# A change to a kernel

A Trainium2 kernel in Tile. Each change is traced through the code before it is run; then its result is given, and at the end why.

## The inputs

From the reference program:

~~~python
kernel_name = 'mk_gnn_ffn_d4_gnn_r16_d9afd5'
~~~

The reference program's inputs, by name, type and shape:

~~~text
x: float32 [625, 512]
src: int32 [20000]
dst: int32 [20000]
edge_type_32: int32 [20000]
edge_weight: float32 [20000]
edge_weight1: float32 [20000, 1]
L0_gnn_weight: float32 [8, 512, 512]
L0_gnn_bias: float32 [512]
L0_ffn_Wg: float32 [512, 16]
L0_ffn_bg: float32 [16]
L0_ffn_We: float32 [16, 512, 512]
L0_ffn_be: float32 [16, 512]
L1_gnn_W_conv: float32 [512, 128]
L1_gnn_b_conv: float32 [128]
L1_gnn_W_lin: float32 [128, 512]
L1_gnn_b_lin: float32 [512]
L1_ffn_gate_weight: float32 [1, 512, 8]
L1_ffn_experts: float32 [8, 512, 512]
L2_gnn_bases: float32 [8, 512, 512]
L2_gnn_w_comp: float32 [32, 8]
L2_gnn_h_bias: float32 [512]
L2_ffn_W_ih: float32 [4, 2048, 512]
L2_ffn_W_hh: float32 [4, 2048, 512]
L2_ffn_b_ih: float32 [4, 2048]
L2_ffn_b_hh: float32 [4, 2048]
L2_ffn_W_sel: float32 [4, 1536]
L2_ffn_b_sel: float32 [4]
L3_gnn_W1: float32 [512, 1024]
L3_gnn_att_src1: float32 [4, 256]
L3_gnn_att_dst1: float32 [4, 256]
L3_gnn_b1: float32 [1024]
L3_gnn_W2: float32 [1024, 1024]
L3_gnn_att_src2: float32 [4, 256]
L3_gnn_att_dst2: float32 [4, 256]
L3_gnn_b2: float32 [1024]
L3_gnn_fcW: float32 [1024, 512]
L3_gnn_fcb: float32 [512]
L3_ffn_r_w1: float32 [512, 128]
L3_ffn_r_b1: float32 [128]
L3_ffn_r_w2: float32 [128, 3]
L3_ffn_r_b2: float32 [3]
L3_ffn_wq0: float32 [512, 512]
L3_ffn_wk0: float32 [512, 512]
L3_ffn_wv0: float32 [512, 512]
L3_ffn_wo0: float32 [512, 512]
L3_ffn_wq1: float32 [512, 512]
L3_ffn_wk1: float32 [512, 256]
L3_ffn_wv1: float32 [512, 256]
L3_ffn_wo1: float32 [512, 512]
L3_ffn_wq2: float32 [512, 512]
L3_ffn_wk2: float32 [512, 64]
L3_ffn_wv2: float32 [512, 64]
L3_ffn_wo2: float32 [512, 512]
~~~

## The kernel

This version passes the check below. Parts that the changes do not touch are left out, as marked.

~~~python
from contextlib import ExitStack
import concourse.bass as bass
import concourse.tile as tile
from concourse import mybir
from concourse._compat import with_exitstack
from concourse.masks import make_identity
F32 = mybir.dt.float32
F16 = mybir.dt.float16
BF16 = mybir.dt.bfloat16
I32 = mybir.dt.int32
U32 = mybir.dt.uint32
AF = mybir.ActivationFunctionType
ALU = mybir.AluOpType
AX = mybir.AxisListType
PSUM = bass.MemoryType.PSUM
DRAM = bass.MemoryType.DRAM
N = 625
D = 512
E = 20000
P = 125
NT = N // P
DC = D // 128
EC = E // P
SPLIT = ((0, 512), (512, N))
class _Kernel:
    def __init__(self, tc, a, out):
        self.tc, self.nc, self.a, self.out = tc, tc.nc, a, out
    def row_bcast(self, ap, n, parts=P):
        return bass.AP(tensor=ap.tensor, offset=ap.offset, ap=[[0, parts], [1, n]])
    def layer_norm(self, pool):
        nc, x = self.nc, self.x
        st = pool.tile([P, NT, 6], F32, name="ln_st")
        mv = pool.tile([P, NT, 2], F32, name="ln_mv")
        rs = pool.tile([P, NT], F32, name="ln_rs")
        xn = pool.tile([P, NT, D], F32, name="ln_x")
# ... lines 36 to 46 left out
    def transpose_nodes(self, src, dst, psum):
        nc = self.nc
        for t in range(NT):
            ps = psum.tile([128, DC, P], F32, name="tr_ps")
            for c in range(DC):
                nc.tensor.transpose(ps[:, c, :], src[:, t, c * 128 : (c + 1) * 128], self.ident[:P, :P])
            nc.vector.tensor_copy(dst[:, :, t * P : (t + 1) * P], ps)
    def setup(self, ctx):
        tc, nc, a = self.tc, self.nc, self.a
        const = self.const = ctx.enter_context(tc.tile_pool(name="const", bufs=1))
        self.dram = ctx.enter_context(tc.tile_pool(name="dram", bufs=1, space=DRAM))
        self.x = const.tile([P, NT, D], F32, name="x")
        nc.sync.dma_start(self.x, a["x"].rearrange("(t p) c -> p t c", p=P))
        self.ident = const.tile([128, 128], F32, name="ident")
        make_identity(nc, self.ident)
        self.eps = const.tile([P, 1], F32, name="eps")
        nc.vector.memset(self.eps, 1e-5)
        self.ones = const.tile([128, 128], F32, name="ones")
        nc.vector.memset(self.ones, 1.0)
        self.iota = const.tile([P, N], F16, name="iota")
        nc.gpsimd.iota(self.iota, pattern=[[1, N]], base=0, channel_multiplier=0,
                       allow_small_or_imprecise_dtypes=True)
        self.node = const.tile([P, NT], F32, name="node")
# ... lines 70 to 72 left out
    def graph(self):
        tc, nc, a, const = self.tc, self.nc, self.a, self.const
        def edges(name, key, dtype):
            e = const.tile([P, EC], dtype, name=name)
            nc.sync.dma_start(e, a[key].rearrange("(p c) -> p c", p=P))
            return e
# ... lines 79 to 83 left out
        self.src = const.tile([P, EC], F32, name="src_f")
        self.dst = const.tile([P, EC], F32, name="dst_f")
        nc.vector.tensor_copy(self.src, self.src_i)
        nc.vector.tensor_copy(self.dst, dst_i)
        self.count = const.tile([P, NT, N], F32, name="count")
        self.deg_w = const.tile([P, NT], F32, name="deg_w")
        with tc.tile_pool(name="graph", bufs=1) as pool, tc.tile_pool(
            name="onehot", bufs=4
        ) as oh, tc.tile_pool(name="graph_ps", bufs=1, space=PSUM) as psum:
            w3 = pool.tile([P, EC, 3], BF16, name="w3")
            rest = pool.tile([P, EC], F32, name="w_rest")
# ... lines 95 to 99 left out
            R = N - 512
            main = [psum.tile([P, 512], F32, name=f"cnt{t}") for t in range(NT)]
            side = [psum.tile([P, 512], F32, name=f"cnt_side{i}") for i in range(2)]
# ... lines 103 to 106 left out
            for c in range(EC):
                s1 = oh.tile([P, N], BF16, name="src_1h")
                d1 = oh.tile([P, N], BF16, name="dst_1h")
# ... lines 110 to 123 left out
    def gather_sum(self, table, width, index, weight, finish):
        tc, nc = self.tc, self.nc
        with tc.tile_pool(name="gather", bufs=6) as gp, tc.tile_pool(
            name="wonehot", bufs=4
        ) as oh, tc.tile_pool(name="gather_ps", bufs=1, space=PSUM) as psum:
            acc = [psum.tile([P, 512], F32, name=f"acc{t}") for t in range(NT)]
            for c in range(EC):
                m = gp.tile([P, width], F32, name="msg")
                nc.gpsimd.indirect_dma_start(
                    out=m, out_offset=None, in_=table,
                    in_offset=bass.IndirectOffsetOnAxis(ap=index[:, c : c + 1], axis=0),
                )
                w1 = oh.tile([P, N], F32, name="dst_w")
                nc.vector.tensor_scalar(w1, self.iota, self.dst[:, c : c + 1], weight[:, c : c + 1],
                                        op0=ALU.is_equal, op1=ALU.mult)
                for t in range(NT):
                    nc.tensor.matmul(acc[t][:, :width], w1[:, t * P : (t + 1) * P], m,
                                     start=c == 0, stop=c == EC - 1)
            for t in range(NT):
                finish(t, acc[t][:, :width])
    def bias_row(self, pool, key, name="bias"):
        b = pool.tile([P, D], F32, name=name)
        self.nc.sync.dma_start(b, self.row_bcast(self.a[key], D))
        return b
    def inv_sqrt(self, pool, deg, name):
        nc = self.nc
        shape = list(deg.shape)
        r = pool.tile(shape, F32, name=name)
        pos = pool.tile(shape, F32, name=name + "_pos")
        nc.vector.tensor_scalar(r, deg, 1e-30, None, op0=ALU.max)
        nc.scalar.activation(r, r, AF.Sqrt)
        nc.vector.reciprocal(r, r)
        nc.vector.tensor_scalar(pos, deg, 0.0, None, op0=ALU.is_gt)
        nc.vector.tensor_mul(r, r, pos)
        return r
    def store(self):
        self.nc.sync.dma_start(self.out.rearrange("(t p) c -> p t c", p=P), self.x)
    def l0_gnn(self):
        tc, nc, a, x = self.tc, self.nc, self.a, self.x
        K = 8
        with ExitStack() as ctx:
            pool = ctx.enter_context(tc.tile_pool(name="ch", bufs=1))
            wp = ctx.enter_context(tc.tile_pool(name="ch_w", bufs=2))
            tp = ctx.enter_context(tc.tile_pool(name="ch_t", bufs=3))
            xn = self.layer_norm(pool)
            bias = self.bias_row(pool, "L0_gnn_bias")
            lap = pool.tile([P, NT, N], F32, name="lap")
            with tc.tile_pool(name="ch_deg", bufs=1) as dp, tc.tile_pool(
                name="ch_deg_ps", bufs=1, space=PSUM
            ) as psum:
                col = psum.tile([P, NT], F32, name="deg_col")
                row = psum.tile([P, 1024], F32, name="deg_row")
# ... lines 176 to 191 left out
            psum = ctx.enter_context(tc.tile_pool(name="ch_ps", bufs=1, space=PSUM))
            acc = [psum.tile([P, D], F32, name=f"ch_acc{t}") for t in range(NT)]
            prev, cur = None, xn
            for k in range(K):
                w = wp.tile([128, DC, D], F32, name="ch_wk")
                nc.sync.dma_start(w, a["L0_gnn_weight"][k].rearrange("(c p) o -> p c o", p=128))
                if k:
                    nxt = tp.tile([P, NT, D], F32, name="ch_x")
                    for t in range(NT):
                        ps = psum.tile([P, D], F32, name="ch_l", bufs=2)
# ... lines 202 to 211 left out
                xT = wp.tile([128, DC, N], F32, name="ch_xT")
                for t in range(NT):
                    ps = psum.tile([128, DC, P], F32, name="ch_tr")
# ... lines 215 to 225 left out
    def l0_ffn(self):
        tc, nc, a, x = self.tc, self.nc, self.a, self.x
        NE = 16
        with tc.tile_pool(name="sw", bufs=1) as pool, tc.tile_pool(
            name="sw_ps", bufs=2, space=PSUM
        ) as psum, tc.tile_pool(name="sw_ps1", bufs=1, space=PSUM) as ps1:
            wg = pool.tile([128, DC, NE], F32, name="wg")
            nc.sync.dma_start(wg, a["L0_ffn_Wg"].rearrange("(c p) e -> p c e", p=128))
            bg = pool.tile([1, NE], F32, name="bg")
            nc.sync.dma_start(bg, a["L0_ffn_bg"].rearrange("(o e) -> o e", o=1))
            xn = self.layer_norm(pool)
            mean = pool.tile([128, DC], F32, name="mean")
            pm = ps1.tile([128, DC], F32, name="mean_ps")
# ... lines 239 to 243 left out
            pl = ps1.tile([1, NE], F32, name="gate_ps")
            for c in range(DC):
                nc.tensor.matmul(pl, mean[:, c : c + 1], wg[:, c, :], start=c == 0, stop=c == DC - 1)
            sc = pool.tile([1, NE], F32, name="scores")
            st = pool.tile([1, 4], F32, name="sm")
# ... lines 249 to 253 left out
            mx = pool.tile([1, 8], F32, name="mx")
            ix = pool.tile([1, 8], U32, name="ix")
            nc.vector.max_with_indices(mx, ix, sc)
            e = nc.sync.value_load(ix[0:1, 0:1], min_val=0, max_val=NE - 1)
            w = pool.tile([128, DC, D], F32, name="we")
# ... lines 259 to 261 left out
            b = pool.tile([1, D], F32, name="be")
            nc.sync.dma_start(b, a["L0_ffn_be"][bass.ds(e, 1), :])
            pg = ps1.tile([P, 1], F32, name="gate_col")
            nc.tensor.matmul(pg, self.ones[:1, :P], mx[:, 0:1], start=True, stop=True)
            gate = pool.tile([P, 1], F32, name="gate")
            nc.vector.tensor_copy(gate, pg)
            xT = pool.tile([128, DC, N], F32, name="xT")
            self.transpose_nodes(xn, xT, psum)
            for t in range(NT):
                ps = psum.tile([P, D], F32, name="y_ps")
# ... lines 272 to 277 left out
    def l1_gnn(self):
        tc, nc, a, x = self.tc, self.nc, self.a, self.x
        H = 128
        with tc.tile_pool(name="gc", bufs=1) as pool:
            wc = pool.tile([128, DC, H], F32, name="wc")
            nc.sync.dma_start(wc, a["L1_gnn_W_conv"].rearrange("(c p) h -> p c h", p=128))
            wl = pool.tile([H, D], F32, name="wl")
            nc.sync.dma_start(wl, a["L1_gnn_W_lin"])
            bc = pool.tile([P, H], F32, name="bc")
            nc.sync.dma_start(bc, self.row_bcast(a["L1_gnn_b_conv"], H))
            bias = self.bias_row(pool, "L1_gnn_b_lin")
            table = self.dram.tile([N, H], F32, name="conv_table")
            xn = self.layer_norm(pool)
            deg = pool.tile([P, NT], F32, name="deg")
            nc.vector.tensor_scalar_add(deg, self.deg_w, 1.0)
            dinv = self.inv_sqrt(pool, deg, "dinv")
            h = pool.tile([P, NT, H], F32, name="h")
            agg = pool.tile([P, NT, H], F32, name="agg")
            with tc.tile_pool(name="gc_ps", bufs=2, space=PSUM) as psum:
                xT = pool.tile([128, DC, N], F32, name="xT")
                self.transpose_nodes(xn, xT, psum)
                for t in range(NT):
                    ps = psum.tile([P, H], F32, name="h_ps")
# ... lines 301 to 304 left out
            nc.sync.dma_start(table.rearrange("(t p) h -> p t h", p=P), h)
            def finish(t, ps):
                nc.vector.tensor_add(agg[:, t, :], ps, h[:, t, :])
                nc.vector.scalar_tensor_tensor(agg[:, t, :], agg[:, t, :], dinv[:, t : t + 1], bc,
                                               op0=ALU.mult, op1=ALU.add)
            self.gather_sum(table, H, self.src_i, self.ew, finish)
            with tc.tile_pool(name="gc_ps2", bufs=2, space=PSUM) as psum, tc.tile_pool(
                name="gc2", bufs=2
            ) as p2:
                for t in range(NT):
                    pt = psum.tile([H, P], F32, name="aggT_ps")
                    nc.tensor.transpose(pt, agg[:, t, :], self.ident[:P, :P])
                    aT = p2.tile([H, P], F32, name="aggT")
                    nc.scalar.copy(aT, pt)
                    ps = psum.tile([P, D], F32, name="lin_ps")
# ... lines 320 to 322 left out
    def l1_ffn(self):
        tc, nc, a, x = self.tc, self.nc, self.a, self.x
        NE, ITERS = 8, 8
        M = N // NE
        with ExitStack() as ctx:
            pool = ctx.enter_context(tc.tile_pool(name="ec", bufs=1))
            p2 = ctx.enter_context(tc.tile_pool(name="ec2", bufs=2))
            psum = ctx.enter_context(tc.tile_pool(name="ec_ps", bufs=2, space=PSUM))
            gw = pool.tile([128, DC, NE], F32, name="gw")
            nc.sync.dma_start(gw, a["L1_ffn_gate_weight"].rearrange("h (c p) e -> p (h c) e", p=128))
            xn = self.layer_norm(pool)
            xT = pool.tile([128, DC, N], F32, name="xT")
            self.transpose_nodes(xn, xT, psum)
            g = pool.tile([P, NT, NE], F32, name="gates")
            for t in range(NT):
                ps = psum.tile([P, NE], F32, name="small_ps")
# ... lines 339 to 342 left out
            for _ in range(ITERS):
                ps = psum.tile([P, NE], F32, name="small_ps")
                for t in range(NT):
                    nc.tensor.matmul(ps, self.ones[:P, :P], g[:, t, :], start=t == 0, stop=t == NT - 1)
                rc = p2.tile([P, NE], F32, name="rc")
                nc.vector.reciprocal(rc, ps)
                nc.vector.tensor_mul(g, g, rc[:, None, :].to_broadcast([P, NT, NE]))
                rr = p2.tile([P, NT], F32, name="rr")
# ... lines 351 to 353 left out
            before = pool.tile([P, NT, N], BF16, name="before")
# ... lines 355 to 357 left out
            gt = pool.tile([P, NT, NE], F32, name="greater")
            eq = pool.tile([P, NT, NE], F32, name="equal")
            scratch = pool.tile([P, N], BF16, name="scratch")
            for e in range(NE):
                pr = psum.tile([P, 1024], F32, name="row_ps", bufs=1)
# ... lines 363 to 366 left out
                row = p2.tile([P, N], F32, name="row")
# ... lines 368 to 376 left out
            sel = pool.tile([P, NT, NE], F32, name="sel")
            nc.vector.tensor_scalar(sel, gt, float(M), None, op0=ALU.is_lt)
            free = pool.tile([P, NT, NE], F32, name="free")
# ... lines 380 to 384 left out
            for e in range(NE):
                w = p2.tile([128, DC, D], F32, name="expert")
                nc.sync.dma_start(w, a["L1_ffn_experts"][e].rearrange("(c p) o -> p c o", p=128))
                for t in range(NT):
                    ps = psum.tile([P, D], F32, name="y_ps")
# ... lines 390 to 392 left out
                    nc.vector.scalar_tensor_tensor(x[:, t, :], ps, sel[:, t, e : e + 1], x[:, t, :],
                                                   op0=ALU.mult, op1=ALU.add)
    def l2_gnn(self):
        tc, nc, a, x = self.tc, self.nc, self.a, self.x
        R, NB = 32, 8
        table = self.dram.tile([R * N, D], F32, name="rel_table")
        with tc.tile_pool(name="rg", bufs=1) as pool, tc.tile_pool(name="rg2", bufs=2) as p2:
            bases = pool.tile([128, NB, DC, D], F32, name="bases")
            for b in range(NB):
                nc.sync.dma_start(bases[:, b], a["L2_gnn_bases"][b].rearrange("(c p) o -> p c o", p=128))
            wc = pool.tile([128, R, NB], F32, name="w_comp")
# ... lines 404 to 407 left out
            with tc.tile_pool(name="rg_ps", bufs=2, space=PSUM) as psum:
                xn = self.layer_norm(pool)
                xT = pool.tile([128, DC, N], F32, name="xT")
                self.transpose_nodes(xn, xT, psum)
                for r in range(R):
                    w = p2.tile([128, DC, D], F32, name="w_rel")
                    nc.scalar.activation(w, bases[:, 0], AF.Copy, scale=wc[:, r, 0:1])
                    wf = w.rearrange("p c o -> p (c o)")
                    for b in range(1, NB):
                        nc.vector.scalar_tensor_tensor(
                            wf, bases[:, b].rearrange("p c o -> p (c o)"), wc[:, r, b : b + 1], wf,
                            op0=ALU.mult, op1=ALU.add,
                        )
                    h = p2.tile([P, NT, D], F32, name="h_rel")
                    for t in range(NT):
                        ps = psum.tile([P, D], F32, name="h_ps")
                        for c in range(DC):
                            nc.tensor.matmul(ps, xT[:, c, t * P : (t + 1) * P], w[:, c, :],
                                             start=c == 0, stop=c == DC - 1)
                        nc.scalar.copy(h[:, t, :], ps)
                    nc.sync.dma_start(
                        table[r * N : (r + 1) * N, :].rearrange("(t p) o -> p t o", p=P), h
                    )
        with tc.tile_pool(name="rs", bufs=1) as pool:
            bias = self.bias_row(pool, "L2_gnn_h_bias")
            row = pool.tile([P, EC], F32, name="row_f")
            idx = pool.tile([P, EC], I32, name="row_i")
            nc.vector.tensor_copy(row, self.type_i)
            nc.vector.scalar_tensor_tensor(row, row, float(N), self.src, op0=ALU.mult, op1=ALU.add)
            nc.vector.tensor_copy(idx, row)
            def finish(t, ps):
                nc.vector.tensor_add(x[:, t, :], x[:, t, :], bias)
                nc.vector.tensor_add(x[:, t, :], ps, x[:, t, :])
            self.gather_sum(table, D, idx, self.ew1, finish)
    def l2_ffn(self):
        tc, nc, a, x = self.tc, self.nc, self.a, self.x
        S, G, B = 4, 8192, 16
        with ExitStack() as ctx:
            wpool = ctx.enter_context(tc.tile_pool(name="whh", bufs=1))
            whh = wpool.tile([128, S, DC, DC, D], F32, name="whh")
            for s in range(S):
                nc.sync.dma_start(
                    whh[:, s].rearrange("p k j n -> p k (j n)"),
                    a["L2_ffn_W_hh"][s].rearrange("k p n -> p k n"),
                )
            wsel = wpool.tile([128, 3 * DC, S], F32, name="wsel")
            nc.sync.dma_start(wsel, a["L2_ffn_W_sel"].rearrange("(k p) s -> p k s", p=128))
            gx = self.dram.tile([N, G], F32, name="gx")
            hs = self.dram.tile([N, D], F32, name="hs")
            xl = self.dram.tile([N, S], F32, name="xl")
            with ExitStack() as gin:
                pool = gin.enter_context(tc.tile_pool(name="gin", bufs=1))
                psum = gin.enter_context(tc.tile_pool(name="gin_ps", bufs=2, space=PSUM))
                xT = pool.tile([128, DC, N], F32, name="xT")
                with tc.tile_pool(name="gin_ln", bufs=1) as lp:
                    self.transpose_nodes(self.layer_norm(lp), xT, psum)
                p2 = gin.enter_context(tc.tile_pool(name="gin2", bufs=2))
                bsel = pool.tile([P, S], F32, name="bsel")
                nc.sync.dma_start(bsel, self.row_bcast(a["L2_ffn_b_sel"], S))
                xls = pool.tile([P, NT, S], F32, name="xls")
                for t in range(NT):
                    ps = psum.tile([P, S], F32, name="xl_ps")
                    for k in range(DC):
                        nc.tensor.matmul(ps, xT[:, k, t * P : (t + 1) * P], wsel[:, 2 * DC + k, :],
                                         start=k == 0, stop=k == DC - 1)
                    nc.vector.tensor_add(xls[:, t, :], ps, bsel)
                nc.sync.dma_start(xl.rearrange("(t p) s -> p t s", p=P), xls)
                wih = a["L2_ffn_W_ih"].rearrange("(k p) g -> p k g", p=128)
                for c in range(G // D):
                    cs = slice(c * D, (c + 1) * D)
                    w = p2.tile([128, DC, D], F32, name="wih")
                    nc.sync.dma_start(w, wih[:, :, cs])
                    b1 = p2.tile([P, D], F32, name="bih")
                    b2 = p2.tile([P, D], F32, name="bhh")
                    nc.scalar.dma_start(b1, self.row_bcast(a["L2_ffn_b_ih"][cs], D))
                    nc.scalar.dma_start(b2, self.row_bcast(a["L2_ffn_b_hh"][cs], D))
                    nc.gpsimd.tensor_add(b1, b1, b2)
                    for t in range(NT):
                        ps = psum.tile([P, D], F32, name="gx_ps")
                        o = p2.tile([P, D], F32, name="gxo", bufs=4)
                        for k in range(DC):
                            nc.tensor.matmul(ps, xT[:, k, t * P : (t + 1) * P], w[:, k, :],
                                             start=k == 0, stop=k == DC - 1)
                        nc.vector.tensor_add(o, ps, b1)
                        nc.sync.dma_start(gx[t * P : (t + 1) * P, cs], o)
            st = ctx.enter_context(tc.tile_pool(name="cell", bufs=1))
            wk = ctx.enter_context(tc.tile_pool(name="cellw", bufs=2))
            psum = ctx.enter_context(tc.tile_pool(name="cell_ps", bufs=2, space=PSUM))
            cT = st.tile([DC, 128], F32, name="c_state")
            hcT = st.tile([128, 2 * DC], F32, name="hc_T")
            hz = st.tile([128, DC, DC * DC], F32, name="h_spread")
            lg = st.tile([1, 8], F32, name="logits")
            nc.vector.memset(hz, 0.0)
            nc.vector.memset(lg, -3.0e38)
            def cell(gates, h, first=False):
                sg = wk.tile([DC, 3, 128], F32, name="sg")
                tg = wk.tile([DC, 128], F32, name="tg")
                nc.scalar.activation(sg, gates[:, 0 : 3 * 128], AF.Sigmoid)
                nc.scalar.activation(tg, gates[:, 3 * 128 :], AF.Tanh)
                if first:
                    nc.vector.tensor_mul(cT, sg[:, 0, :], tg)
                else:
                    ig = wk.tile([DC, 128], F32, name="ig")
                    nc.vector.tensor_mul(cT, cT, sg[:, 1, :])
                    nc.vector.tensor_mul(ig, sg[:, 0, :], tg)
                    nc.vector.tensor_add(cT, cT, ig)
                tcn = wk.tile([DC, 128], F32, name="tcn")
                nc.scalar.activation(tcn, cT, AF.Tanh)
                nc.vector.tensor_mul(h, sg[:, 2, :], tcn)
                ps = psum.tile([128, 2 * DC], F32, name="hc_ps")
                nc.tensor.transpose(ps[:, DC:], cT, self.ident[:DC, :DC])
                nc.tensor.transpose(ps[:, :DC], h, self.ident[:DC, :DC])
                nc.vector.tensor_copy(hcT, ps)
                nc.vector.tensor_copy(
                    hz[:, :, 0 : DC * DC : DC + 1],
                    ps[:, :DC, None].to_broadcast([128, DC, DC]),
                )
            g0 = st.tile([DC, 2, 256], F32, name="g0")
            h0 = st.tile([DC, 128], F32, name="h0")
            nc.sync.dma_start(
                g0, gx[0, :].rearrange("(q j s n) -> s j q n", q=2, j=DC, s=S)[0]
            )
            cell(g0.rearrange("j q n -> j (q n)"), h0, first=True)
            nc.sync.dma_start(hs[0, :].rearrange("(j n) -> j n", j=DC), h0)
            gx_rows = gx.rearrange("t (r n) -> (t r) n", r=8)
            xl_flat = xl.rearrange("(o t) s -> o (t s)", o=1)
            with tc.For_i(0, (N - 1) // B) as i:
                gxb = wk.tile([128, S, 256], F32, name="gxb")
                nc.sync.dma_start(
                    gxb.rearrange("p s n -> p (s n)"), gx_rows[bass.ds(i * (8 * B) + 8, 8 * B), :]
                )
                xlb = wk.tile([1, B, S], F32, name="xlb")
                nc.sync.dma_start(
                    xlb.rearrange("o t s -> o (t s)"), xl_flat[:, bass.ds(i * (S * B) + S, S * B)]
                )
                hb = wk.tile([DC, B, 128], F32, name="hb")
                for t in range(B):
                    pl = psum.tile([1, S], F32, name="lg_ps")
                    for k in range(2 * DC):
                        nc.tensor.matmul(pl, hcT[:, k : k + 1], wsel[:, k, :],
                                         start=k == 0, stop=k == 2 * DC - 1)
                    nc.vector.tensor_add(lg[:, :S], pl, xlb[:, t, :])
                    mx = wk.tile([1, 8], F32, name="mx")
                    ix = wk.tile([1, 8], U32, name="ix")
                    nc.vector.max_with_indices(mx, ix, lg)
                    s = nc.tensor.value_load(ix[0:1, 0:1], min_val=0, max_val=S - 1)
                    pg = psum.tile([DC, D], F32, name="gate_ps")
                    for k in range(DC):
                        for j in range(DC):
                            nc.tensor.matmul(
                                pg, hz[:, k, j * DC : (j + 1) * DC],
                                whh[:, bass.ds(s, 1), k, j, :].rearrange("p o n -> p (o n)"),
                                start=k == 0 and j == 0, stop=False,
                            )
                    for q in range(2):
                        nc.tensor.matmul(
                            pg[:, q * 256 : (q + 1) * 256],
                            self.ident[:, t * 8 + q * DC : t * 8 + (q + 1) * DC],
                            gxb[:, bass.ds(s, 1), :].rearrange("p o n -> p (o n)"),
                            start=False, stop=q == 1,
                        )
                    cell(pg, hb[:, t, :])
                nc.sync.dma_start(
                    hs[bass.ds(i * B + 1, B), :].rearrange("t (j n) -> j t n", j=DC), hb
                )
            for t in range(NT):
                hsb = wk.tile([P, D], F32, name="hsb")
                nc.sync.dma_start(hsb, hs[t * P : (t + 1) * P, :])
                nc.vector.tensor_add(x[:, t, :], x[:, t, :], hsb)
    def l3_gnn(self):
        tc, nc, a, x = self.tc, self.nc, self.a, self.x
        HEADS, HID = 4, 256
        HC = HEADS * HID
        with ExitStack() as ctx:
            pool = ctx.enter_context(tc.tile_pool(name="ga", bufs=1))
            p2 = ctx.enter_context(tc.tile_pool(name="ga2", bufs=2))
            xn = self.layer_norm(pool)
            cnt = pool.tile([P, NT, N], F32, name="cnt_loops")
            neg = pool.tile([P, NT, N], F32, name="neg")
            for t in range(NT):
                nc.vector.scalar_tensor_tensor(cnt[:, t, :], self.iota, self.node[:, t : t + 1],
                                               self.count[:, t, :], op0=ALU.is_equal, op1=ALU.add)
                nc.vector.tensor_scalar(neg[:, t, :], cnt[:, t, :], 0.0, -1e30, op0=ALU.is_equal,
                                        op1=ALU.mult)
            fT = pool.tile([128, HC // 128, N], F32, name="fT")
            with tc.tile_pool(name="ga_tr", bufs=2, space=PSUM) as psum:
                self.transpose_nodes(xn, fT[:, :DC, :], psum)
            def layer(n, kc):
                h = pool.tile([P, NT, HC], F32, name="h")
                att = pool.tile([P, 2, HC], F32, name="att")
                nc.sync.dma_start(att[:, 0, :], self.row_bcast(a[f"L3_gnn_att_src{n}"], HC))
                nc.sync.dma_start(att[:, 1, :], self.row_bcast(a[f"L3_gnn_att_dst{n}"], HC))
                b = pool.tile([128, HC // 128], F32, name="b")
                nc.sync.dma_start(b, a[f"L3_gnn_b{n}"].rearrange("(c p) -> p c", p=128))
                al = pool.tile([P, 2, HEADS, NT], F32, name="al")
                scr = pool.tile([P, HID], F32, name="scr")
                wsrc = a[f"L3_gnn_W{n}"].rearrange("(c p) o -> p c o", p=128)
                with tc.tile_pool(name="ga_h", bufs=2, space=PSUM) as psum:
                    for lo in range(0, HC, 512):
                        w = p2.tile([128, 8, 512], F32, name="w")
                        nc.sync.dma_start(w[:, :kc], wsrc[:, :, lo : lo + 512])
                        for t in range(NT):
                            ps = psum.tile([P, 512], F32, name="h_ps")
                            for c in range(kc):
                                nc.tensor.matmul(ps, fT[:, c, t * P : (t + 1) * P], w[:, c, :],
                                                 start=c == 0, stop=c == kc - 1)
                            nc.scalar.copy(h[:, t, lo : lo + 512], ps)
                for t in range(NT):
                    for hd in range(HEADS):
                        for s in range(2):
                            cs = slice(hd * HID, (hd + 1) * HID)
                            nc.vector.scalar_tensor_tensor(
                                scr, h[:, t, cs], 1.0, att[:, s, cs], op0=ALU.mult, op1=ALU.mult,
                                accum_out=al[:, s, hd, t : t + 1],
                            )
                with tc.tile_pool(name="ga_ps", bufs=2, space=PSUM) as psum:
                    for hd in range(HEADS):
                        attention(h, al, b, hd, psum)
            def attention(h, al, b, hd, psum):
                pr = psum.tile([P, 1024], F32, name="blk_ps")
                for t in range(NT):
                    o = t * P if t < 4 else 512
                    nc.tensor.transpose(pr[:, o : o + P],
                                        al[:, 0, hd, t : t + 1].to_broadcast([P, P]),
                                        self.ident[:P, :P])
                row = p2.tile([P, N], F32, name="row")
                nc.scalar.copy(row[:, : 4 * P], pr[:, : 4 * P])
                nc.scalar.copy(row[:, 4 * P :], pr[:, 512 : 512 + P])
                m = p2.tile([P, NT], F32, name="m")
                sm = p2.tile([P, NT], F32, name="sm")
                ad = al[:, 1, hd, :]
                pT = p2.tile([P, NT, N], F32, name="pT", bufs=1)
                z = p2.tile([P, NT, N], F32, name="z", bufs=1)
# ... lines 641 to 657 left out
                for c in range(HID // 128):
                    cc = hd * (HID // 128) + c
                    ps = psum.tile([128, 1024], F32, name="o_ps")
# ... lines 661 to 668 left out
            with tc.tile_pool(name="ga_fc", bufs=2, space=PSUM) as psum:
                w = p2.tile([128, 8, 512], F32, name="w")
                nc.sync.dma_start(w, a["L3_gnn_fcW"].rearrange("(c p) o -> p c o", p=128))
                for t in range(NT):
                    ps = psum.tile([P, D], F32, name="fc_ps")
# ... lines 674 to 678 left out
    def transpose_square(self, src, dst, t, psum):
        nc = self.nc
        ps = psum.tile([P, 1024], F32, name="blk_ps")
        for k in range(NT):
            o = k * P if k < 4 else 512
            nc.tensor.transpose(ps[:, o : o + P], src[:, k * P : (k + 1) * P], self.ident[:P, :P])
        ts = slice(t * P, (t + 1) * P)
        nc.scalar.copy(dst[:, :4, ts], ps[:, : 4 * P].rearrange("p (k q) -> p k q", q=P))
        nc.vector.tensor_copy(dst[:, 4, ts], ps[:, 512 : 512 + P])
    def l3_ffn(self):
        tc, nc, a, x = self.tc, self.nc, self.a, self.x
        HEADS, DK, NO, RH = 8, 64, 3, 128
        with ExitStack() as ctx:
            pool = ctx.enter_context(tc.tile_pool(name="at", bufs=1))
            p2 = ctx.enter_context(tc.tile_pool(name="at2", bufs=2))
            r1 = pool.tile([128, DC, RH], F32, name="r1")
            nc.sync.dma_start(r1, a["L3_ffn_r_w1"].rearrange("(c p) h -> p c h", p=128))
            rb1 = pool.tile([RH, 1], F32, name="rb1")
            nc.sync.dma_start(rb1, a["L3_ffn_r_b1"].rearrange("(p o) -> p o", o=1))
            r2 = pool.tile([RH, NO], F32, name="r2")
            nc.sync.dma_start(r2, a["L3_ffn_r_w2"])
            rb2 = pool.tile([1, NO], F32, name="rb2")
            nc.sync.dma_start(rb2, a["L3_ffn_r_b2"].rearrange("(o e) -> o e", o=1))
            xn = self.layer_norm(pool)
            xT = pool.tile([128, DC, N], F32, name="xT")
            mean = pool.tile([128, DC], F32, name="mean")
            hid = pool.tile([RH, 1], F32, name="hid")
            sc = pool.tile([1, 8], F32, name="scores")
            st = pool.tile([1, 4], F32, name="sm")
            mx = pool.tile([1, 8], F32, name="mx")
            ix = pool.tile([1, 8], U32, name="ix")
            with tc.tile_pool(name="at_ps0", bufs=1, space=PSUM) as ps1:
                self.transpose_nodes(xn, xT, ps1)
                pm = ps1.tile([128, DC], F32, name="mean_ps")
# ... lines 713 to 717 left out
                ph = ps1.tile([RH, 1], F32, name="hid_ps")
# ... lines 719 to 721 left out
                pl = ps1.tile([1, NO], F32, name="lg_ps")
# ... lines 723 to 733 left out
            for name in ("wq", "wk", "wv", "wo"):
                w = pool.tile([128, DC, D], F32, name=name)
# ... lines 736 to 740 left out
            qT = pool.tile([128, DC, N], F32, name="qT")
            kT = pool.tile([128, DC, N], F32, name="kT")
            v = pool.tile([P, NT, D], F32, name="v")
            oT = pool.tile([128, DC, N], F32, name="oT")
            psum = ctx.enter_context(tc.tile_pool(name="at_ps", bufs=2, space=PSUM))
            for dst, w in ((qT, wq), (kT, wk)):
                for m in range(DC):
                    ps = psum.tile([128, 1024], F32, name="big_ps")
# ... lines 749 to 753 left out
            for t in range(NT):
                ps = psum.tile([P, 1024], F32, name="big_ps")
# ... lines 756 to 760 left out
            for hd in range(HEADS):
                rows, m = slice((hd % 2) * DK, (hd % 2 + 1) * DK), hd // 2
                pT = p2.tile([P, NT, N], F32, name="pT")
                for t in range(NT):
                    ps = psum.tile([P, 1024], F32, name="big_ps")
# ... lines 766 to 768 left out
                    sm = p2.tile([P, 4], F32, name="smx")
                    nc.vector.tensor_reduce(sm[:, 0:1], ps[:, :N], axis=AX.X, op=ALU.max)
                    nc.vector.tensor_scalar_mul(sm[:, 1:2], sm[:, 0:1], -scale)
                    p = p2.tile([P, N], F32, name="p")
# ... lines 773 to 777 left out
                ps = psum.tile([128, 1024], F32, name="big_ps")
# ... lines 779 to 783 left out
            for t in range(NT):
                ps = psum.tile([P, 1024], F32, name="big_ps")
# ... lines 786 to 789 left out
_STAGES = ("l0_gnn", "l0_ffn", "l1_gnn", "l1_ffn", "l2_gnn", "l2_ffn", "l3_gnn", "l3_ffn")
@with_exitstack
def kernel_body(ctx: ExitStack, tc, a, out):
    k = _Kernel(tc, a, out)
    k.setup(ctx)
    for stage in _STAGES:
        getattr(k, stage)()
    k.store()
def _layouts(a):
    import numpy as np
    a = {k: np.asarray(v) for k, v in a.items()}
# ... lines 801 to 810 left out
        sets = []
# ... lines 812 to 820 left out
def kernel(**inputs):
# ... lines 822 to 825 left out
    for name, v in _layouts(inputs).items():
        arrays[f"in_{name}"] = v
        aps[name] = nc.dram_tensor(
            f"in_{name}", v.shape, mybir.dt.from_np(v.dtype), kind="ExternalInput"
        ).ap()
    out = nc.dram_tensor("out", (N, D), F32, kind="ExternalOutput").ap()
# ... lines 832 to 836 left out
~~~

## The check

Each version is built for the chip and then run in the instruction-level simulator with its race detector on. The run must end, and the outputs must be finite and agree with the reference within bounds. A version can fail by a data race, a semaphore race, a deadlock, NaN or inf, wrong values, a read of memory that it has not written, or a refusal by the build. The simulator fills memory that was never written with NaN and refuses most reads of bytes that still belong to an earlier tile. Tile gives a tile its slot at its first write; tiles of one tag take their slots in the order in which the code first writes them, while other ready work may be reordered; a deadlock over slots is found when the kernel is built.

## Change 1, to the kernel above

~~~diff
--- before.py
+++ after.py
@@ -441,20 +441,32 @@
             self.gather_sum(table, D, idx, self.ew1, finish)
     def l2_ffn(self):
         tc, nc, a, x = self.tc, self.nc, self.a, self.x
-        S, G, B = 4, 8192, 16
+        S, G, ROW = 4, 8192, 2052
         with ExitStack() as ctx:
             wpool = ctx.enter_context(tc.tile_pool(name="whh", bufs=1))
             whh = wpool.tile([128, S, DC, DC, D], F32, name="whh")
             for s in range(S):
-                nc.sync.dma_start(
-                    whh[:, s].rearrange("p k j n -> p k (j n)"),
-                    a["L2_ffn_W_hh"][s].rearrange("k p n -> p k n"),
-                )
-            wsel = wpool.tile([128, 3 * DC, S], F32, name="wsel")
-            nc.sync.dma_start(wsel, a["L2_ffn_W_sel"].rearrange("(k p) s -> p k s", p=128))
-            gx = self.dram.tile([N, G], F32, name="gx")
+                for j in range(DC):
+                    rows = a["L2_ffn_W_hh"][s, j].rearrange("(b n) (j g) -> n b j g", n=32, g=D)
+                    for b in range(DC):
+                        nc.sync.dma_start(whh[32 * j : 32 * j + 32, s, b, :, 0:256], rows[:, b, :, 256:512])
+                        nc.sync.dma_start(whh[32 * j : 32 * j + 32, s, b, :, 256:512], rows[:, b, :, 0:256])
+            wsel = wpool.tile([128, DC, S], F32, name="wsel")
+            nc.sync.dma_start(
+                wsel, a["L2_ffn_W_sel"][2 * D : 3 * D, :].rearrange("(k p) s -> p k s", p=128)
+            )
+            wrep = wpool.tile([128, 2, 128], F32, name="wrep")
+            nc.vector.memset(wrep, 0.0)
+            wt = a["L2_ffn_W_sel"].tensor
+            for j in range(DC):
+                for v in range(2):
+                    nc.scalar.dma_start(
+                        wrep[32 * j : 32 * j + S, v, :],
+                        bass.AP(tensor=wt, offset=a["L2_ffn_W_sel"].offset + (v * D + j * 128) * S,
+                                ap=[[1, S], [S, 128]]),
+                    )
+            gxp = self.dram.tile([N, DC, 3, ROW], BF16, name="gxp")
             hs = self.dram.tile([N, D], F32, name="hs")
-            xl = self.dram.tile([N, S], F32, name="xl")
             with ExitStack() as gin:
                 pool = gin.enter_context(tc.tile_pool(name="gin", bufs=1))
                 psum = gin.enter_context(tc.tile_pool(name="gin_ps", bufs=2, space=PSUM))
@@ -464,17 +476,28 @@
                 p2 = gin.enter_context(tc.tile_pool(name="gin2", bufs=2))
                 bsel = pool.tile([P, S], F32, name="bsel")
                 nc.sync.dma_start(bsel, self.row_bcast(a["L2_ffn_b_sel"], S))
+                def summands(out, value, shape):
+                    rest = p2.tile([P] + shape, F32, name="rest_%d" % len(shape))
+                    nc.scalar.copy(out[:, 0], value)
+                    nc.gpsimd.tensor_sub(rest, value, out[:, 0])
+                    nc.scalar.copy(out[:, 1], rest)
+                    nc.vector.tensor_sub(out[:, 2], rest, out[:, 1])
                 xls = pool.tile([P, NT, S], F32, name="xls")
+                xl3 = pool.tile([P, 3, NT, S], BF16, name="xl3")
                 for t in range(NT):
                     ps = psum.tile([P, S], F32, name="xl_ps")
                     for k in range(DC):
-                        nc.tensor.matmul(ps, xT[:, k, t * P : (t + 1) * P], wsel[:, 2 * DC + k, :],
+                        nc.tensor.matmul(ps, xT[:, k, t * P : (t + 1) * P], wsel[:, k, :],
                                          start=k == 0, stop=k == DC - 1)
                     nc.vector.tensor_add(xls[:, t, :], ps, bsel)
-                nc.sync.dma_start(xl.rearrange("(t p) s -> p t s", p=P), xls)
+                summands(xl3, xls, [NT, S])
+                for t in range(NT):
+                    for j in range(DC):
+                        nc.scalar.dma_start(gxp[t * P : (t + 1) * P, j, :, 4 * D :], xl3[:, :, t, :])
                 wih = a["L2_ffn_W_ih"].rearrange("(k p) g -> p k g", p=128)
                 for c in range(G // D):
                     cs = slice(c * D, (c + 1) * D)
+                    off, j, s0 = (256, 0)[c // 8], c // 2 % 4, c % 2 * 2
                     w = p2.tile([128, DC, D], F32, name="wih")
                     nc.sync.dma_start(w, wih[:, :, cs])
                     b1 = p2.tile([P, D], F32, name="bih")
@@ -484,96 +507,145 @@
                     nc.gpsimd.tensor_add(b1, b1, b2)
                     for t in range(NT):
                         ps = psum.tile([P, D], F32, name="gx_ps")
-                        o = p2.tile([P, D], F32, name="gxo", bufs=4)
+                        o = p2.tile([P, D], F32, name="gxo")
+                        o3 = p2.tile([P, 3, D], BF16, name="gxo3")
                         for k in range(DC):
                             nc.tensor.matmul(ps, xT[:, k, t * P : (t + 1) * P], w[:, k, :],
                                              start=k == 0, stop=k == DC - 1)
                         nc.vector.tensor_add(o, ps, b1)
-                        nc.sync.dma_start(gx[t * P : (t + 1) * P, cs], o)
-            st = ctx.enter_context(tc.tile_pool(name="cell", bufs=1))
-            wk = ctx.enter_context(tc.tile_pool(name="cellw", bufs=2))
-            psum = ctx.enter_context(tc.tile_pool(name="cell_ps", bufs=2, space=PSUM))
-            cT = st.tile([DC, 128], F32, name="c_state")
-            hcT = st.tile([128, 2 * DC], F32, name="hc_T")
-            hz = st.tile([128, DC, DC * DC], F32, name="h_spread")
-            lg = st.tile([1, 8], F32, name="logits")
-            nc.vector.memset(hz, 0.0)
-            nc.vector.memset(lg, -3.0e38)
-            def cell(gates, h, first=False):
-                sg = wk.tile([DC, 3, 128], F32, name="sg")
-                tg = wk.tile([DC, 128], F32, name="tg")
-                nc.scalar.activation(sg, gates[:, 0 : 3 * 128], AF.Sigmoid)
-                nc.scalar.activation(tg, gates[:, 3 * 128 :], AF.Tanh)
-                if first:
-                    nc.vector.tensor_mul(cT, sg[:, 0, :], tg)
-                else:
-                    ig = wk.tile([DC, 128], F32, name="ig")
-                    nc.vector.tensor_mul(cT, cT, sg[:, 1, :])
-                    nc.vector.tensor_mul(ig, sg[:, 0, :], tg)
-                    nc.vector.tensor_add(cT, cT, ig)
-                tcn = wk.tile([DC, 128], F32, name="tcn")
-                nc.scalar.activation(tcn, cT, AF.Tanh)
-                nc.vector.tensor_mul(h, sg[:, 2, :], tcn)
-                ps = psum.tile([128, 2 * DC], F32, name="hc_ps")
-                nc.tensor.transpose(ps[:, DC:], cT, self.ident[:DC, :DC])
-                nc.tensor.transpose(ps[:, :DC], h, self.ident[:DC, :DC])
-                nc.vector.tensor_copy(hcT, ps)
-                nc.vector.tensor_copy(
-                    hz[:, :, 0 : DC * DC : DC + 1],
-                    ps[:, :DC, None].to_broadcast([128, DC, DC]),
-                )
-            g0 = st.tile([DC, 2, 256], F32, name="g0")
-            h0 = st.tile([DC, 128], F32, name="h0")
-            nc.sync.dma_start(
-                g0, gx[0, :].rearrange("(q j s n) -> s j q n", q=2, j=DC, s=S)[0]
-            )
-            cell(g0.rearrange("j q n -> j (q n)"), h0, first=True)
-            nc.sync.dma_start(hs[0, :].rearrange("(j n) -> j n", j=DC), h0)
-            gx_rows = gx.rearrange("t (r n) -> (t r) n", r=8)
-            xl_flat = xl.rearrange("(o t) s -> o (t s)", o=1)
-            with tc.For_i(0, (N - 1) // B) as i:
-                gxb = wk.tile([128, S, 256], F32, name="gxb")
-                nc.sync.dma_start(
-                    gxb.rearrange("p s n -> p (s n)"), gx_rows[bass.ds(i * (8 * B) + 8, 8 * B), :]
-                )
-                xlb = wk.tile([1, B, S], F32, name="xlb")
-                nc.sync.dma_start(
-                    xlb.rearrange("o t s -> o (t s)"), xl_flat[:, bass.ds(i * (S * B) + S, S * B)]
-                )
-                hb = wk.tile([DC, B, 128], F32, name="hb")
-                for t in range(B):
-                    pl = psum.tile([1, S], F32, name="lg_ps")
-                    for k in range(2 * DC):
-                        nc.tensor.matmul(pl, hcT[:, k : k + 1], wsel[:, k, :],
-                                         start=k == 0, stop=k == 2 * DC - 1)
-                    nc.vector.tensor_add(lg[:, :S], pl, xlb[:, t, :])
-                    mx = wk.tile([1, 8], F32, name="mx")
-                    ix = wk.tile([1, 8], U32, name="ix")
-                    nc.vector.max_with_indices(mx, ix, lg)
-                    s = nc.tensor.value_load(ix[0:1, 0:1], min_val=0, max_val=S - 1)
-                    pg = psum.tile([DC, D], F32, name="gate_ps")
-                    for k in range(DC):
-                        for j in range(DC):
-                            nc.tensor.matmul(
-                                pg, hz[:, k, j * DC : (j + 1) * DC],
-                                whh[:, bass.ds(s, 1), k, j, :].rearrange("p o n -> p (o n)"),
-                                start=k == 0 and j == 0, stop=False,
-                            )
-                    for q in range(2):
-                        nc.tensor.matmul(
-                            pg[:, q * 256 : (q + 1) * 256],
-                            self.ident[:, t * 8 + q * DC : t * 8 + (q + 1) * DC],
-                            gxb[:, bass.ds(s, 1), :].rearrange("p o n -> p (o n)"),
-                            start=False, stop=q == 1,
-                        )
-                    cell(pg, hb[:, t, :])
-                nc.sync.dma_start(
-                    hs[bass.ds(i * B + 1, B), :].rearrange("t (j n) -> j t n", j=DC), hb
-                )
+                        summands(o3, o, [D])
+                        for s in range(2):
+                            at = (s0 + s) * D + off
+                            nc.sync.dma_start(gxp[t * P : (t + 1) * P, j, :, at : at + 256],
+                                              o3[:, :, s * 256 : (s + 1) * 256])
+            self.recurrence(ctx, whh, wrep, gxp, hs)
+            pool = ctx.enter_context(tc.tile_pool(name="hsb", bufs=2))
             for t in range(NT):
-                hsb = wk.tile([P, D], F32, name="hsb")
+                hsb = pool.tile([P, D], F32, name="hsb")
                 nc.sync.dma_start(hsb, hs[t * P : (t + 1) * P, :])
                 nc.vector.tensor_add(x[:, t, :], x[:, t, :], hsb)
+    def recurrence(self, ctx, whh, wrep, gxp, hs):
+        tc, nc = self.tc, self.nc
+        S, ROW, HB = 4, 2052, 5
+        PE, DVE, ACT, SP = nc.tensor, nc.vector, nc.scalar, nc.sync
+        st = ctx.enter_context(tc.tile_pool(name="cell", bufs=1))
+        psum = ctx.enter_context(tc.tile_pool(name="cell_ps", bufs=1, space=PSUM))
+        f = lambda name, *shape: st.tile([128, *shape], F32, name=name)
+        c, cf, ig, so, tg, tcn, ow, hT = (f(n, 128) for n in ("c", "cf", "ig", "so", "tg", "tcn", "ow", "hT"))
+        sif, scr, pa, hb = f("sif", 256), f("scr", 2, 128), f("pa", 2), f("hb", 2 * HB, 128)
+        mx = st.tile([1, 8], F32, name="mx")
+        ix = st.tile([1, 8], U32, name="ix")
+        gs = st.tile([128, ROW], BF16, name="gs")
+        pick = st.tile([128, 128], BF16, name="pick")
+        quarter = f("quarter", DC)
+        three = st.tile([128, 1], BF16, name="three")
+        sets = f("sets", S)
+        A = psum.tile([128, D], F32, name="gate_a")
+        B = psum.tile([128, D], F32, name="gate_b")
+        lg = psum.tile([1, D], F32, name="logits")
+        nc.vector.tensor_reduce(
+            quarter, self.ident[:, : 3 * DC].rearrange("p (j q) -> p j q", q=3), axis=AX.X, op=ALU.add
+        )
+        nc.vector.tensor_copy(
+            pick.rearrange("p (j r) -> p j r", r=32), quarter[:, :, None].to_broadcast([128, DC, 32])
+        )
+        nc.vector.tensor_copy(three, quarter[:, 0:1])
+        nc.vector.tensor_reduce(
+            sets, self.ident.rearrange("p (j r) -> p r j", r=32)[:, :S, :], axis=AX.X, op=ALU.add
+        )
+        nc.vector.memset(gs, 0.0)
+        nc.vector.memset(c, 0.0)
+        nc.vector.memset(lg[:, :8], -3.0e38)
+        sem = lambda n: tc.alloc_semaphore("cell_" + n)
+        s_gx, s_free, s_a, s_b, s_lg, s_act, s_c, s_v, s_pc, s_ph, s_h, s_ix, s_t, s_out = (
+            sem(n) for n in "gx free a b lg act c v pc ph h ix t out".split()
+        )
+        def after(ins, s, value):
+            return ins.wait_op(s, value, "sem-ge")
+        def gates(s, wait=None):
+            for j in range(DC):
+                q = slice(32 * j, 32 * j + 32)
+                m = PE.matmul(A[q, :384], pick[:, q], gs[:, s * D + 128 : (s + 1) * D],
+                              start=True, stop=wait is None)
+            if wait is None:
+                m.then_inc(s_a)
+            for j in range(DC):
+                q = slice(32 * j, 32 * j + 32)
+                m = PE.matmul(B[q, :128], pick[:, q], gs[:, s * D : s * D + 128],
+                              start=True, stop=wait is None)
+            m.then_inc(s_free if wait else s_b)
+            if wait is None:
+                PE.drain().then_inc(s_free)
+                return
+            for out, lo, hi, done in ((A[:, :384], 128, D, s_a), (B[:, :128], 0, 128, s_b)):
+                for b in range(DC):
+                    for j in range(DC):
+                        m = PE.matmul(out[32 * j : 32 * j + 32], hT[:, 32 * b : 32 * b + 32],
+                                      whh[:, s, b, j, lo:hi], start=False, stop=b == DC - 1)
+                        if wait:
+                            wait(m)
+                            wait = None
+                m.then_inc(done)
+        with tc.tile_critical():
+            after(PE.nop(), s_gx, 16)
+            gates(0)
+            step, rows, picks = (PE.alloc_register("cell_" + n) for n in ("step", "rows", "picks"))
+            PE.reg_mov(step, 1)
+            PE.reg_mov(rows, 32)
+            PE.reg_mov(picks, 2)
+            with PE.Fori(0, N - 1):
+                after(PE.matmul(lg[:, :S], three, gs[:, S * D :], start=True, stop=False), s_gx, rows)
+                after(PE.matmul(lg[:, :S], pa[:, 0:1], sets, start=False, stop=False), s_pc, step)
+                after(PE.matmul(lg[:, :S], pa[:, 1:2], sets, start=False, stop=True), s_ph, step).then_inc(s_lg)
+                after(PE.reg_add(rows, rows, 16), s_ix, picks)
+                s = PE.value_load(ix[0:1, 0:1], min_val=0, max_val=S - 1)
+                for arm in PE.Switch(s, S):
+                    gates(arm, lambda m: after(m, s_t, step))
+                PE.reg_add(step, step, 1)
+                PE.reg_add(picks, picks, 2)
+            for t in range(N):
+                after(ACT.activation(sif, A[:, 128:384], AF.Sigmoid), s_a, t + 1).then_inc(s_act)
+                ACT.activation(tg, A[:, 0:128], AF.Tanh).then_inc(s_act)
+                after(ACT.activation(so, B[:, 0:128], AF.Sigmoid), s_b, t + 1).then_inc(s_act)
+                after(ACT.activation(tcn, c, AF.Tanh), s_c, t + 1).then_inc(s_act)
+            for t in range(N):
+                h = hb[:, t % (2 * HB), :]
+                after(DVE.tensor_mul(cf, sif[:, 128:256], c), s_act, 4 * t + 1).then_inc(s_v)
+                after(DVE.tensor_mul(ig, sif[:, 0:128], tg), s_act, 4 * t + 2).then_inc(s_v)
+                after(DVE.tensor_add(c, cf, ig), s_v, 3 * t + 2).then_inc(s_c)
+                if t < N - 1:
+                    after(
+                        DVE.scalar_tensor_tensor(scr[:, 0], c, 1.0, wrep[:, 1], op0=ALU.mult,
+                                                 op1=ALU.mult, accum_out=pa[:, 0:1]), s_c, t + 1,
+                    ).then_inc(s_pc)
+                after(DVE.tensor_mul(ow, so, wrep[:, 0]), s_act, 4 * t + 3).then_inc(s_v)
+                if t < N - 1:
+                    DVE.wait_ge(s_v, 3 * t + 3)
+                    after(
+                        DVE.scalar_tensor_tensor(scr[:, 1], ow, 1.0, tcn, op0=ALU.mult,
+                                                 op1=ALU.mult, accum_out=pa[:, 1:2]), s_act, 4 * t + 4,
+                    ).then_inc(s_ph)
+                if t >= 2 * HB:
+                    DVE.wait_ge(s_out, 16 * (t // HB - 1))
+                after(DVE.tensor_mul(h, so, tcn), s_act, 4 * t + 4).then_inc(s_h)
+                if t < N - 1:
+                    after(DVE.max(mx, lg[:, :8]), s_lg, t + 1).then_inc(s_ix)
+                    after(DVE.max_index(ix, mx, lg[:, :8]), s_ix, 2 * t + 1).then_inc(s_ix)
+                    after(DVE.transpose(hT, h), s_h, t + 1).then_inc(s_t)
+            for t in range(N):
+                d = SP.dma_start(gs[: 3 * DC, :], gxp[t].rearrange("j q g -> (j q) g"))
+                if t:
+                    after(d, s_free, t)
+                d.then_inc(s_gx, 16)
+                if t % HB == HB - 1:
+                    g = t // HB
+                    after(
+                        SP.dma_start(
+                            hs[g * HB : (g + 1) * HB, :].rearrange("t (j n) -> j t n", j=DC),
+                            hb.rearrange("(j r) t n -> j r t n", r=32)[:, 0, g % 2 * HB : (g % 2 + 1) * HB, :],
+                        ), s_h, t + 1,
+                    ).then_inc(s_out, 16)
+            SP.wait_ge(s_out, 16 * (N // HB))
     def l3_gnn(self):
         tc, nc, a, x = self.tc, self.nc, self.a, self.x
         HEADS, HID = 4, 256
~~~

### Trace

1. Hunks.
- Hunk 1: `whh` is reloaded per (s, j, b) with swapped 256-column halves; `wsel` shrinks to [128,4,4]; new `wrep` [128,2,128]; `gx` and `xl` become bf16 DRAM `gxp` [625,4,3,2052].
- Hunk 2: `summands` splits fp32 into three bf16 parts; `xl3` goes to `gxp` columns 2048:2052; `off, j, s0` are derived from c.
- Hunk 3: `o3` goes to `gxp`; the `For_i` loop and its Tile-made waits are replaced by `recurrence`, a `tile_critical` block with 14 semaphores and PSUM tiles A, B, lg.

2. Layouts. The contents of `_layouts` are left out. The old view `(q j s n)` with n=256 has a q stride of 4096 (8 chunks), a j stride of 1024 (2 chunks) and two sets per chunk. This matches c//8, c//2%4 and c%2*2. Old column order was i,f,o,g. With the halves swapped it is o,g,i,f. So B = columns 0:128 = o, and A = columns 128:512 = g,i,f. `tg` reads A[0:128], `sif` reads A[128:384] as i then f, and `so` reads B. All agree. All 2052 columns of `gxp` get written: 4 sets × 512, plus 4.

3. Recurrent product. Partition 32j+r of `h` holds hidden chunk j, replicated over r. The Trainium skill, "VectorE: DVE Perf Modes", states that the DVE transpose acts on 32×32 blocks only. So hT[32j+n, 32b+r] = h_j[32b+n]. The load puts W_hh[s, j] row 32b+n at whh[32j+n, s, b]. Contraction over 128 partitions and four values of b covers all 512 hidden units. `W_hh[s, j]` has shape [128, 2048], so `(b n) (j g)` fits.

4. Constants. `quarter[p, j]` is 1 for p in 3j..3j+2, so `pick[:, q]` sums the three summands of chunk j. `three` sums rows 0..2. `gs` rows 12..127 are zeroed by `memset(gs, 0.0)`. `sets[p, r]` is 1 where p%32 equals r. `wrep[32j+s, v, n]` = W_sel[vD+128j+n, s], and the other rows are zeroed. `pa[:,0]` pairs c with v=1 and `pa[:,1]` pairs h with v=0, as the old `hcT` did. The logits are right.

5. PSUM accumulation. Each `start=True` matmul writes one quadrant of A or B. The Trainium skill, "PSUM — Partial Sum Buffer", gives the zero region as bank × written quadrants, so j+1 does not clear j. In lg, the start matmul writes columns 0:4. Columns 4:8 keep the data of `memset(lg[:, :8], -3.0e38)`. Three banks are in use.

6. Counts, t=0. The SP DMA raises s_gx to 16. `gates(0)` raises s_a=1 and s_b=1, then s_free=1 through `drain`. ACT raises s_act to 1..3. DVE raises s_v to 1 and 2, then s_c=1. ACT raises s_act=4. DVE then raises s_pc=1, s_v=3, s_ph=1 and s_h=1. SP loads gxp[1] after s_free≥1, giving s_gx=32. PE trip step=1 waits for 32, s_pc≥1 and s_ph≥1, then raises s_lg=1. DVE raises s_ix to 2 (picks=2) and s_t=1. In the last trip, step=624, rows=16·625=10000 and picks=1248. These equal the SP total and 2·624. No wait is unreachable.

7. Does DMA t+1 overwrite `gs` under a reader? In trip t, s_free reaches t+1 on the last B pick matmul. Matmuls complete in program order per the PSUM page, so the lg read of `gs` and the A picks are done. SP's `after(d, s_free, t)` orders the overwrite. s_gx has one DMA in flight at a time.

8. Do trip t+1's start matmuls overwrite A or B under ACT? They follow `after(PE.reg_add(rows...), s_ix, picks)` and the value load. s_ix=2t+2 follows DVE waits on s_act≥4t+4, which counts all four ACT instructions, including `tg`. Closed. `hT` is rewritten only after `max` waits for s_lg≥t+1. That increment comes from a matmul that follows the last `hT` readers. `pa` is rewritten after s_act≥4t+1, which follows s_a≥t+1 and therefore the lg matmuls. `ix` is rewritten after s_lg of the next trip, which is issued after the load. `mx` is read after s_ix≥2t+1.

9. ACT writes against DVE reads. `sif`(t+1) follows s_a≥t+2, which follows s_ix≥2t+2, signalled after all DVE readers. `c`(t+1) is written after the DVE wait s_act≥4t+6, beyond `tcn`(t). The `c` read by `cf` is covered by the earlier wait `s_c, t + 1`. `ow` is read after `wait_ge(s_v, 3 * t + 3)`.

10. `hb` ring. Slot t%10 is rewritten from t=10 after `wait_ge(s_out, 16 * (t // HB - 1))`. At t=10 it waits for 16 (group 0, slots 0..4). At t=15 it waits for 32 (group 1). At t=620 it waits for 16·123, so group 122, which used the same half. The slot arithmetic is right. The read of partitions 0, 32, 64, 96 steps partitions in dim 0 only.

11. Can different increments meet an s_out wait? Group 0's store is issued after s_h≥5, and group 1's after s_h≥10. Group 1 needs only `h`(9), which DVE writes with no s_out wait, since the wait begins at `t >= 2 * HB`. SP does not wait on s_out before issuing group 1. Between the two stores SP waits only on s_free and s_h. So no wait on s_out keeps the two stores apart. DVE's wait s_out≥16 at t=10 stands right beside group 1's issue.

12. Is group 0's completion implied some other way? The `gs` loads t=5..9 complete between the stores on the same queue, but they use s_gx. The Trainium skill, "DMA: Bandwidth & Descriptors", says completion is not FIFO per issuing engine. It also says that two DMAs in flight on one semaphore can fill a count early. Here the slowest dim is 4, so k=4 and the sequencer adds 12 at once. Group 0's issue alone gives 12, and group 1's issue adds another 12, so the two issues alone account for 24≥16. The `gs` load has 12 partitions, so k=12 covers engines 0..3, and its strongly ordered increment would in practice trail group 0's writes there. No wait on s_out orders group 1's increments after group 0's, so the value 16 counts as reachable by increments from either store. The same holds at every group: 123 groups reach this pattern.

13. Build risks. These include register-valued waits on matmuls, `Fori` and `Switch` on PE alone, matmul output at PSUM partition 96, and a GpSimd subtract with mixed fp32 and bf16 SBUF operands. The operands are legal for their memories. For these builder forms the Trainium skill does not say. SBUF during `gin`: `whh` 128 KiB, `wrep` 1, `xT` about 10, and p2 about 2×(8+2+2+2+3+2)=38 KiB. The total is near 178 KiB, well under 208.

14. Weighing. Layouts, counts and the buffer hand-offs close. The s_out semaphore does not: the stores of groups 0 and 1 increment it with no wait on s_out between their issues, and the wait for 16 at t=10 can be met by either. That is first met near t=9 to 10 and rests on printed lines. A build refusal would come earlier but rests on unknown builder behaviour. A semaphore race is forecast, with a pass as the next most likely result.

Verdict before the run: it fails with a semaphore race (chance of passing: 27 in 100).

### Result

The version failed with a semaphore race.

~~~text
SemaphoreRace: DVE (I-14348) waits for semaphore $113 cell_out >= 16, which can be met by SP (I-21720) (incremented it to 16) and also by SP (I-21726) (incremented it to 32): on hardware the wait may pass after either.
~~~

## Trying a fix

Steps 11 and 12 found it: `cell_out >= 16` is DVE's wait at t=10, I-21720 is group 0's store reaching 16, and I-21726 group 1's reaching 32. A repair can order each store after the previous one's completion; a wait on SP does so for every group.

~~~diff
--- before.py
+++ after.py
@@ -640,4 +640,6 @@
                 if t % HB == HB - 1:
                     g = t // HB
+                    if g:
+                        SP.wait_ge(s_out, 16 * g)
                     after(
                         SP.dma_start(
~~~

Store g is now issued only after s_out reaches 16·g, so its increments follow all those that DVE's wait for 16·(t // HB - 1) counts. The closing wait for 2000 keeps its total. No cycle arises: store g-1 is already issued and needs nothing further from SP. No buffer or semaphore is added. The remaining risk is a fault in values or in a later hand-off that the race hid; the counts in steps 6 to 10 hold. Chance of passing: 83 in 100.

The patched version passed the check.

The pass confirms that a wait before each later store removes the race and brings no deadlock; the patched version was not run on a chip. It cures the fault, because the order is a real wait on completion. SP's later `gs` loads queue behind that wait. No other printed place needs mending.

## Why change 1 failed

An increment that a wait did not count is harmless if it is ordered after the wait, or after the increments that the wait counted. The changed code gave group 1's increment neither order. The Trainium skill, "DMA: Bandwidth & Descriptors", likewise asks for one semaphore per in-flight slot. Before the change, Tile made the waits for `hb`.

A chip is likely unharmed even by the failing version (not run), for the reason in step 12, if the DMAs carry the printed dims.

The trace in hindsight. Step 11 decided it, and steps 6 to 10 hold.

Step 13 is false in "near 178 KiB, well under 208". It omits the `const` pool, whose printed tiles add about 25.7 KiB (`x` 10,240 B, `count` 12,500 B, and smaller ones). That gives about 203 KiB before the left-out edge tiles. Step 13 also counts a matmul output at PSUM partition 96 among its unknowns, but the Trainium skill's page "TensorE: Matmul & The Clock Gate" allows outputs that start at partitions 0, 32, 64 and 96.

The failing version built, which settles the space and the doubts over `Fori`, `Switch` and register-valued waits for the builder. The patched version leaves the layouts untouched and passes in the simulator. Step 12's engine counts rest on dims assumed from the printed views.

To carry over. When a hand-synchronised ring lets two store DMAs be in flight, check each wait on their completion semaphore: every increment that it does not count must be ordered after the wait, or after the increments that it counts. A semaphore for each slot can give this, if the slot's next store follows the wait. So can a later DMA that is issued only after the wait itself, or after another wait for the earlier DMA's full count.
